# Reordering of start-up loads and constants, and sharing the last batch's normalisation among three engines

A Trainium2 kernel in raw Bass, reviewed for correctness before it was run.

## The reference

~~~python
import numpy as np
import jax
import jax.numpy as jnp
def _softmax(x, axis=-1):
    return jax.nn.softmax(x, axis=axis)
def _gelu(x):
    return jax.nn.gelu(x, approximate=True)
def _silu(x):
    return jax.nn.silu(x)
def _sigmoid(x):
    return jax.nn.sigmoid(x)
def _layernorm(x, axis=-1, eps=1e-05):
    m = jnp.mean(x, axis=axis, keepdims=True)
    v = jnp.var(x, axis=axis, keepdims=True)
    return (x - m) / jnp.sqrt(v + eps)
def _scatter_add(tgt, idx, src, axis=0):
    return tgt.at[idx].add(src)
def _segment_sum(src, seg, n):
    return jax.ops.segment_sum(src, seg, n)
kernel_name = 'mk_xattn_seq_d1_seqx_r2_dae718'
def setup_inputs(seed: int=0):
    np.random.seed(seed)
    _w = jnp.asarray
    def _rec_inputs():
        import jax
        import jax.numpy as jnp
        _rk = jax.random.key(seed)
        x = 7.22e-05 + 1 * jax.random.normal(jax.random.fold_in(_rk, 1), (32, 256, 2048), jnp.float32)
        _lenS = 256 - jax.random.randint(jax.random.fold_in(_rk, 7), (32,), 0, max(1, 256 // 4) + 1, jnp.int32)
        _lenS2 = 256 - jax.random.randint(jax.random.fold_in(_rk, 8), (32,), 0, max(1, 256 // 4) + 1, jnp.int32)
        _ctx_4096P = jax.random.normal(jax.random.fold_in(_rk, 11), (32, 16, 2048), jnp.float32)
        _ctx_4096c = jax.random.dirichlet(jax.random.fold_in(_rk, 511), 0.3 * jnp.ones((16,), jnp.float32), (32, 256))
        _ctx_4096t = jnp.einsum('bsk,bkd->bsd', _ctx_4096c, _ctx_4096P)
        _ctx_4096t = _ctx_4096t * jax.lax.rsqrt(jnp.mean(jnp.square(_ctx_4096t)) + 1e-12) * 0.953939
        ctx_4096 = 4.13588e-05 + 0.999923 * (_ctx_4096t + 0.3 * jax.random.normal(jax.random.fold_in(_rk, 611), (32, 256, 2048), jnp.float32))
        _validS = jnp.arange(256)[None, :] < _lenS[:, None]
        _validS2 = jnp.arange(256)[None, :] < _lenS2[:, None]
        _causal = jnp.tril(jnp.ones((256, 256), dtype=bool))
        mask_Bx1x4096_ff1 = jnp.where(jnp.ones((32, 1, 2048), dtype=bool), 1.0, 0.0).astype(jnp.float32)
        return (x, ctx_4096, mask_Bx1x4096_ff1)
    x, ctx_4096, mask_Bx1x4096_ff1 = _rec_inputs()
    def _L0_xattn_setup():
        import jax, jax.numpy as jnp
        import numpy as np
        NUM_HEADS = 8
        CHUNK = 64
        EPS = 1e-05
        NEG = -1000000000.0
        def _chunk_attn(q, k, v, masks, W_in, b_in, W_out, b_out):
            N, C, T = q.shape
            H, Dh = (NUM_HEADS, C // NUM_HEADS)
            nc = T // CHUNK
            Wq, Wk, Wv = jnp.split(W_in, 3, axis=0)
            bq, bk, bv = jnp.split(b_in, 3, axis=0)
            def proj(t, W, b):
                t = t.transpose(0, 2, 1) @ W.T + b
                return t.reshape(N, nc, CHUNK, H, Dh)
            qh = proj(q, Wq, bq)
            kh = proj(k, Wk, bk)
            vh = proj(v, Wv, bv)
            scale = 1.0 / jnp.sqrt(jnp.asarray(Dh, q.dtype))
            scores = jnp.einsum('bnqhd,bnkhd->bnhqk', qh, kh) * scale
            km = masks[:, 0, :].reshape(N, nc, CHUNK)
            scores = scores + jnp.where(km[:, :, None, None, :] > 0, 0.0, NEG)
            attn = jax.nn.softmax(scores, axis=-1)
            out = jnp.einsum('bnhqk,bnkhd->bnqhd', attn, vh).reshape(N, T, C)
            out = out @ W_out.T + b_out
            out = out.transpose(0, 2, 1) * masks
            return out
        key = jax.random.key(seed)
        ks = jax.random.split(key, 8)
        N, C, T = (4, 256, 2048)
        x = jax.random.normal(ks[0], (N, C, T), dtype=jnp.float32)
        q = jax.random.normal(ks[1], (N, C, T), dtype=jnp.float32)
        k = jax.random.normal(ks[2], (N, C, T), dtype=jnp.float32)
        v = jax.random.normal(ks[3], (N, C, T), dtype=jnp.float32)
        masks = jnp.ones((N, 1, T), dtype=jnp.float32)
        s = 1.0 / np.sqrt(C)
        W_in = jax.random.normal(ks[4], (3 * C, C), dtype=jnp.float32) * s
        b_in = jnp.zeros((3 * C,), dtype=jnp.float32)
        W_out = jax.random.normal(ks[5], (C, C), dtype=jnp.float32) * s
        b_out = jnp.zeros((C,), dtype=jnp.float32)
        return {'x': x, 'q': q, 'k': k, 'v': v, 'masks': masks, 'W_in': W_in, 'b_in': b_in, 'W_out': W_out, 'b_out': b_out}
    _L0_xattn_all = _L0_xattn_setup()
    _L0_xattn_in = {k: v for k, v in _L0_xattn_all.items() if k in ('W_in', 'b_in', 'W_out', 'b_out')}
    del _L0_xattn_all
    return {'x': x, 'ctx_4096': ctx_4096, 'mask_Bx1x4096_ff1': mask_Bx1x4096_ff1, 'L0_xattn_W_in': _L0_xattn_in['W_in'], 'L0_xattn_b_in': _L0_xattn_in['b_in'], 'L0_xattn_W_out': _L0_xattn_in['W_out'], 'L0_xattn_b_out': _L0_xattn_in['b_out']}
def reference(x, ctx_4096, mask_Bx1x4096_ff1, L0_xattn_W_in, L0_xattn_b_in, L0_xattn_W_out, L0_xattn_b_out):
    import jax
    import jax.numpy as jnp
    def _L0_xattn_ref(x, q, k, v, masks, W_in, b_in, W_out, b_out):
        import jax, jax.numpy as jnp
        import numpy as np
        NUM_HEADS = 8
        CHUNK = 64
        EPS = 1e-05
        NEG = -1000000000.0
        def _chunk_attn(q, k, v, masks, W_in, b_in, W_out, b_out):
            N, C, T = q.shape
            H, Dh = (NUM_HEADS, C // NUM_HEADS)
            nc = T // CHUNK
            Wq, Wk, Wv = jnp.split(W_in, 3, axis=0)
            bq, bk, bv = jnp.split(b_in, 3, axis=0)
            def proj(t, W, b):
                t = t.transpose(0, 2, 1) @ W.T + b
                return t.reshape(N, nc, CHUNK, H, Dh)
            qh = proj(q, Wq, bq)
            kh = proj(k, Wk, bk)
            vh = proj(v, Wv, bv)
            scale = 1.0 / jnp.sqrt(jnp.asarray(Dh, q.dtype))
            scores = jnp.einsum('bnqhd,bnkhd->bnhqk', qh, kh) * scale
            km = masks[:, 0, :].reshape(N, nc, CHUNK)
            scores = scores + jnp.where(km[:, :, None, None, :] > 0, 0.0, NEG)
            attn = jax.nn.softmax(scores, axis=-1)
            out = jnp.einsum('bnhqk,bnkhd->bnqhd', attn, vh).reshape(N, T, C)
            out = out @ W_out.T + b_out
            out = out.transpose(0, 2, 1) * masks
            return out
        out = _chunk_attn(q, k, v, masks, W_in, b_in, W_out, b_out) + x
        mu = jnp.mean(out, axis=2, keepdims=True)
        var = jnp.mean(jnp.square(out - mu), axis=2, keepdims=True)
        return (out - mu) * jax.lax.rsqrt(var + EPS)
    x = _L0_xattn_ref(x, ctx_4096, ctx_4096, ctx_4096, mask_Bx1x4096_ff1, L0_xattn_W_in, L0_xattn_b_in, L0_xattn_W_out, L0_xattn_b_out)
    return x
_drawn_inputs = setup_inputs
def setup_inputs(seed=0):
    import zlib
    import numpy as np
    out = dict(_drawn_inputs(seed))
    spreads = {'L0_xattn_b_in': (0.0, 0.484), 'L0_xattn_b_out': (0.0, 0.8)}
    factors = {}
    for name, (base, spread) in spreads.items():
        noise = np.random.default_rng([zlib.crc32(name.encode()), seed]).standard_normal(out[name].shape)
        drawn = base * np.exp(spread * noise) if base else spread * noise
        out[name] = jnp.asarray(drawn.astype(out[name].dtype))
    for name, factor in factors.items():
        out[name] = (out[name] * factor).astype(out[name].dtype)
    return out
~~~

## The kernel before

This version passed the check below.

~~~python
from contextlib import ExitStack
import concourse.bass as bass
from concourse import mybir
F32 = mybir.dt.float32
F32R = mybir.dt.float32r
BF16 = mybir.dt.bfloat16
ALU = mybir.AluOpType
ACT = mybir.ActivationFunctionType
AX_X = mybir.AxisListType.X
P = 128
BATCHES, C, T = 32, 256, 2048
HEADS, DH, CHUNK = 8, 32, 64
HALVES = C // P
ROWS = P // DH
BLOCK = 512
BLOCKS = T // BLOCK
TPB = BLOCK // P
UNIT = 256
UPB = BLOCK // UNIT
UNITS = T // UNIT
CPU = UNIT // CHUNK
SQ = 32
V_RING = 3
TPU = UNIT // P
SLOTS = ROWS * CPU
EPS = 1e-5
SCALE = DH ** -0.5
BIG = 2.0 ** 80
def attention_kernel(nc, x, ctx_in, mask, w_in_t, b_in, w_out_t, b_out, out):
    stack = ExitStack()
    with stack:
        def sb(name, shape, dt):
            return stack.enter_context(nc.sbuf_tensor(name, shape, dt))
        def banks(name, n):
            return stack.enter_context(nc.psum_tensor(name, [P, n, 512], F32))
        def sem(name):
            return stack.enter_context(nc.semaphore(name))
        ctx_raw = sb("ctx_raw", [P, BLOCKS, HALVES, BLOCK], F32)
        x_raw = sb("x_raw", [P, 2, HALVES, BLOCK], F32)
        mask_all = sb("mask_all", [P, BLOCKS, BLOCK], F32)
        y = sb("y", [P, 2, HALVES, BLOCKS, BLOCK], F32)
        w_hi = sb("w_hi", [P, HALVES, 3 * C], F32R)
        w_lo = sb("w_lo", [P, HALVES, 3 * C], F32R)
        wo_hi = sb("wo_hi", [P, HALVES, C], F32R)
        wo_lo = sb("wo_lo", [P, HALVES, C], F32R)
        b_cols = sb("b_cols", [P, 6], F32)
        bo_cols = sb("bo_cols", [P, HALVES], F32)
        b_final = sb("b_final", [P, HALVES], F32)
        ones_row = sb("ones_row", [P, CHUNK], BF16)
        minus_half = sb("minus_half", [P, HALVES], F32)
        ctx_hi = sb("ctx_hi", [P, 2, HALVES, BLOCK], F32R)
        ctx_lo = sb("ctx_lo", [P, 2, HALVES, BLOCK], F32R)
        q_f = sb("q_f", [P, 2, HALVES, BLOCK], F32)
        k_f = sb("k_f", [P, 2, HALVES, BLOCK], F32)
        v_f = sb("v_f", [P, V_RING, UPB, TPU, C], F32)
        v_x = sb("v_x", [P, V_RING, UPB, TPU, P], F32)
        neg_rows = sb("neg_rows", [P, 2, BLOCK], BF16)
        row_max = sb("row_max", [P, SLOTS], F32)
        prob = sb("prob", [P, 2, ROWS, CPU, CHUNK], F32)
        sums = sb("sums", [P, SLOTS], F32)
        recip = sb("recip", [P, 2, SLOTS], F32)
        squares = sb("squares", [P, 2, 2, SLOTS, SQ], F32)
        prob_t = sb("prob_t", [P, 2, 2, SLOTS, SQ], F32)
        o_hi = sb("o_hi", [P, 2, UPB, HALVES, UNIT], F32R)
        o_lo = sb("o_lo", [P, 2, UPB, HALVES, UNIT], F32R)
        o_f = sb("o_f", [P, HALVES, UNIT], F32)
        stats = sb("stats", [P, HALVES, BLOCKS, 6], F32)
        mean_var = sb("mean_var", [P, HALVES, 2], F32)
        var_eps = sb("var_eps", [P, HALVES], F32)
        rstd = sb("rstd", [P, HALVES], F32)
        shift = sb("shift", [P, HALVES], F32)
        w_raw = y[:, 0, 0, :, :].rearrange("p a b -> p (a b)")[:, 0:HALVES * 3 * C].rearrange(
            "p (h n) -> p h n", h=HALVES)
        wo_raw = y[:, 0, 0, :, :].rearrange("p a b -> p (a b)")[:, HALVES * 3 * C:HALVES * 4 * C].rearrange(
            "p (h n) -> p h n", h=HALVES)
        proj_bank = banks("proj_bank", 2)
        score_bank = banks("score_bank", 4)
        o_bank = banks("o_bank", 2)
        w_loaded = sem("w_loaded")
        ctx_loaded = [sem(f"ctx_loaded{j}") for j in range(BLOCKS)]
        mask_loaded = [sem(f"mask_loaded{j}") for j in range(BLOCKS)]
        x_loaded = [sem(f"x_loaded{j}") for j in range(2)]
        out_stored = [[sem(f"out_stored{i}{j}") for j in range(BLOCKS)] for i in range(2)]
        pool_const = sem("pool_const")
        dve_const = sem("dve_const")
        pe_const = sem("pe_const")
        ctx_hi_done = sem("ctx_hi_done")
        ctx_lo_done = sem("ctx_lo_done")
        q_proj = sem("q_proj")
        k_proj = sem("k_proj")
        v_proj = sem("v_proj")
        out_proj = sem("out_proj")
        q_f_done = sem("q_f_done")
        k_f_done = sem("k_f_done")
        v_f_done = sem("v_f_done")
        v_moved = [sem(f"v_moved{i}") for i in range(V_RING)]
        neg_done = sem("neg_done")
        rows_done = sem("rows_done")
        max_done = sem("max_done")
        less_done = sem("less_done")
        exp_done = sem("exp_done")
        sums_done = sem("sums_done")
        recip_done = sem("recip_done")
        norm_done = sem("norm_done")
        turned = sem("turned")
        squares_copied = sem("squares_copied")
        moved = [sem(f"moved{u}") for u in range(UNITS)]
        pv_done = sem("pv_done")
        o_hi_done = sem("o_hi_done")
        o_f_done = sem("o_f_done")
        o_lo_done = [sem("o_lo_done0"), sem("o_lo_done1")]
        y_done = sem("y_done")
        added = sem("added")
        stats_done = sem("stats_done")
        mean_done = sem("mean_done")
        rstd_done = sem("rstd_done")
        shift_done = sem("shift_done")
        z_done = sem("z_done")
        block = stack.enter_context(nc.Block())
        def count(B, per, n):
            return B * per + n
        def there(B, n, per):
            return 0 <= per * B + n < per * BATCHES
        def unit_there(B, u):
            return there(B, u, UNITS)
        def block_there(B, n):
            return there(B, n, BLOCKS)
        def batch_there(B, n=0):
            return there(B, n, 1)
        def wait(eng, semaphore, value):
            if value > 0:
                eng.wait_ge(semaphore, value)
        rows = score_bank[:, :, 0:UNIT].rearrange("p r (c k) -> p r c k", k=CHUNK)
        o_units = o_bank[:, :, 0:UNIT]
        def slots(a):
            return a.rearrange("p (r c) -> p r c", c=CPU).unsqueeze(3).broadcast_to([P, ROWS, CPU, CHUNK])
        def batches(steps):
            for B in range(-1, BATCHES + 2):
                steps(B)
        @block.sync
        def _(sp):
            sp.dma_start(w_raw, w_in_t.rearrange("(h p) n -> p h n", p=P)).then_inc(w_loaded, 16)
            sp.dma_start(wo_raw, w_out_t.rearrange("(h p) n -> p h n", p=P)).then_inc(w_loaded, 16)
            sp.dma_start(b_cols[:, :], b_in).then_inc(w_loaded, 16)
            sp.dma_start(bo_cols[:, :], b_out).then_inc(w_loaded, 16)
            def load_ctx(n):
                if not block_there(0, n):
                    return
                wait(sp, ctx_lo_done, 2 * (n - BLOCKS + 1))
                sp.dma_start(ctx_raw[:, n % BLOCKS, :, :],
                             ctx_in[bass.ds(n // BLOCKS, 1), :, n % BLOCKS * BLOCK:(n % BLOCKS + 1) * BLOCK].rearrange(
                                 "b (f p) t -> p (b f) t", p=P)).then_inc(ctx_loaded[n % BLOCKS], 16)
            def load_mask(n):
                if not block_there(0, n):
                    return
                wait(sp, y_done, 2 * (n - BLOCKS + 1))
                sp.dma_start(mask_all[:, n % BLOCKS, :],
                             mask[bass.ds(n // BLOCKS, 1), :, n % BLOCKS * BLOCK:(n % BLOCKS + 1) * BLOCK].rearrange(
                                 "b a t -> (b a) t").broadcast_to([P, BLOCK])).then_inc(mask_loaded[n % BLOCKS], 16)
            def load_x(n):
                if not block_there(0, n):
                    return
                wait(sp, added, 2 * (n - 1))
                sp.dma_start(x_raw[:, n % 2, :, :],
                             x[bass.ds(n // BLOCKS, 1), :, n % BLOCKS * BLOCK:(n % BLOCKS + 1) * BLOCK].rearrange(
                                 "b (f p) t -> p (b f) t", p=P)).then_inc(x_loaded[n % 2], 16)
            def store(n):
                if not block_there(0, n):
                    return
                batch, j = n // BLOCKS, n % BLOCKS
                sp.wait_ge(z_done, 2 * n + 2)
                sp.dma_start(out[bass.ds(batch, 1), :, j * BLOCK:(j + 1) * BLOCK].rearrange(
                    "b (f p) t -> p (b f) t", p=P), y[:, batch % 2, :, j, :]).then_inc(out_stored[batch % 2][j], 16)
            def move_values(n):
                if not block_there(0, n):
                    return
                sp.wait_ge(v_f_done, 2 * (n + 1))
                wait(sp, pv_done, UPB * (n - V_RING + 1))
                for f in range(HALVES):
                    there, here = slice((1 - f) * CHUNK, (2 - f) * CHUNK), slice(f * CHUNK, (f + 1) * CHUNK)
                    sp.dma_start(v_x[here, n % V_RING, :, :, :].rearrange("p h t n -> p (h t) n"),
                                 v_f[there, n % V_RING, :, :, f * P:(f + 1) * P].rearrange(
                                     "p h t n -> p (h t) n")).then_inc(v_moved[n % V_RING], 16)
            def move_probs(B, u):
                if not unit_there(B, u):
                    return
                sp.wait_ge(squares_copied, count(B, UNITS, u + 1))
                for f in range(HALVES):
                    for a in range(2):
                        b = 1 - a
                        source = slice(f * CHUNK + a * SQ, f * CHUNK + (a + 1) * SQ)
                        target = slice(f * CHUNK + b * SQ, f * CHUNK + (b + 1) * SQ)
                        sp.dma_start(prob_t[target, u % 2, a, :, :],
                                     squares[source, u % 2, b, :, :]).then_inc(moved[u], 16)
            for n in range(BLOCKS):
                load_ctx(n)
                if n < 2:
                    load_mask(n)
            for n in range(2):
                load_x(n)
                load_mask(n + 2)
            def steps(B):
                for u in range(UNITS):
                    j, h = BLOCKS * B + u // UPB, u % UPB
                    if h == 1:
                        if j >= 2:
                            load_mask(j + 2)
                        move_values(j + 1)
                        if j >= -2:
                            load_ctx(j + 6)
                    elif j >= 3:
                        load_x(j - 1)
                    store(BLOCKS * (B - 1) + u - 6 if u >= 6 else BLOCKS * (B - 2) + u + 2 if u < 2 else -1)
                    move_probs(B, u)
            batches(steps)
            for i in range(2):
                for j in range(BLOCKS):
                    sp.wait_ge(out_stored[i][j], 16 * BATCHES // 2)
        @block.tensor
        def _(pe):
            pe.wait_ge(w_loaded, 64)
            for f in range(HALVES):
                for h in range(HALVES):
                    last = pe.matmul(o_bank[:, 1, f:f + 1], wo_raw[:, h, f * P:(f + 1) * P],
                                     b_cols[:, 4 + h:5 + h], start=(h == 0), stop=(h == 1))
            last.then_inc(pe_const, 1)
            def project_qk(B, n, f, proj, col):
                terms = [(w_hi, ctx_hi), (w_lo, ctx_hi), (w_hi, ctx_lo)]
                for a, (w, c) in enumerate(terms):
                    for h in range(HALVES):
                        last = pe.matmul(proj_bank[:, f, :], w[:, h, col + f * P:col + (f + 1) * P],
                                         c[:, n % 2, h, :], start=(a == 0 and h == 0), stop=(a == 2 and h == 1))
                last.then_inc(proj, 1)
            def project_q(B, n, f):
                if not block_there(B, n):
                    return
                pe.wait_ge(k_f_done, count(B, 2 * BLOCKS, 2 * n + f + 1))
                project_qk(B, n, f, q_proj, 0)
            def project_k(B, n, f):
                if not block_there(B, n):
                    return
                if f == 0:
                    pe.wait_ge(ctx_hi_done, count(B, 2 * BLOCKS, 2 * (n + 1)))
                    pe.wait_ge(ctx_lo_done, count(B, 2 * BLOCKS, 2 * (n + 1)))
                if block_there(B, n - 1):
                    pe.wait_ge(v_f_done, count(B, 2 * BLOCKS, 2 * (n - 1) + f + 1))
                project_qk(B, n, f, k_proj, C)
            def project_v(B, n, f):
                if not block_there(B, n):
                    return
                if block_there(B, n - 3):
                    pe.wait_ge(y_done, count(B, 2 * BLOCKS, 2 * (n - 3) + f + 1))
                else:
                    pe.wait_ge(q_f_done, count(B, 2 * BLOCKS, 2 * n + f + 1))
                for t in range(2):
                    terms = [(ctx_hi, w_hi), (ctx_hi, w_lo), (ctx_lo, w_hi)]
                    for a, (c, w) in enumerate(terms):
                        for h in range(HALVES):
                            tok = (2 * f + t) * P
                            last = pe.matmul(proj_bank[:, f, t * C:(t + 1) * C], c[:, n % 2, h, tok:tok + P],
                                             w[:, h, 2 * C:3 * C], start=(a == 0 and h == 0),
                                             stop=(a == 2 and h == 1))
                last.then_inc(v_proj, 1)
            def project_out(B, m, f):
                if not block_there(B, m):
                    return
                if f == 0:
                    pe.wait_ge(o_hi_done, count(B, UNITS, UPB * (m + 1)))
                if block_there(B, m + 3):
                    pe.wait_ge(q_f_done, count(B, 2 * BLOCKS, 2 * (m + 3) + f + 1))
                elif block_there(B, m + 2):
                    pe.wait_ge(v_f_done, count(B, 2 * BLOCKS, 2 * (m + 2) + f + 1))
                else:
                    pe.wait_ge(y_done, count(B, 2 * BLOCKS, 2 * (m - 1) + f + 1))
                terms = [(wo_hi, o_hi), (wo_lo, o_hi), (wo_hi, o_lo)]
                for a, (w, o) in enumerate(terms):
                    if f == 0 and a == 2:
                        for h in range(UPB):
                            pe.wait_ge(o_lo_done[h], count(B, BLOCKS, m + 1))
                    for h in range(HALVES):
                        last = pe.matmul(proj_bank[:, f, :], w[:, h, f * P:(f + 1) * P], o[:, m % 2, :, h, :],
                                         start=(a == 0 and h == 0), stop=(a == 2 and h == 1))
                last.then_inc(out_proj, 1)
            def scores(B, u):
                if not unit_there(B, u):
                    return
                j, h = u // UPB, u % UPB
                if h == 0:
                    pe.wait_ge(neg_done, count(B, BLOCKS, j + 1))
                    pe.wait_ge(q_f_done, count(B, 2 * BLOCKS, 2 * (j + 1)))
                    pe.wait_ge(k_f_done, count(B, 2 * BLOCKS, 2 * (j + 1)))
                wait(pe, less_done, count(B, UNITS, u))
                for r in range(ROWS):
                    masked = neg_rows[r * DH:r * DH + 1, j % 2, h * UNIT:(h + 1) * UNIT]
                    for f in range(HALVES):
                        pe.matmul(score_bank[f * CHUNK:(f + 1) * CHUNK, r, 0:UNIT], ones_row[r * DH:r * DH + 1, :],
                                  masked, start=True, stop=False, skip_group_check=True)
                for c in range(CPU):
                    tokens = slice(h * UNIT + c * CHUNK, h * UNIT + (c + 1) * CHUNK)
                    for r in range(ROWS):
                        head = slice(r * DH, (r + 1) * DH)
                        for f in range(HALVES):
                            last = pe.matmul(score_bank[f * CHUNK:(f + 1) * CHUNK, r, c * CHUNK:(c + 1) * CHUNK],
                                             q_f[head, j % 2, f, tokens], k_f[head, j % 2, f, tokens], start=False,
                                             stop=(c == CPU - 1), skip_group_check=True)
                last.then_inc(rows_done, 1)
            def probs_times_v(B, u):
                if not unit_there(B, u):
                    return
                j, h = u // UPB, u % UPB
                n = BLOCKS * B + j
                pe.wait_ge(v_f_done, 2 * n + h + 1)
                pe.wait_ge(v_moved[n % V_RING], 32 * (n // V_RING + 1))
                if h == 0:
                    wait(pe, o_lo_done[1], n)
                else:
                    pe.wait_ge(o_f_done, n + 1)
                pe.wait_ge(moved[u % UNITS], 64 * (n // BLOCKS + 1))
                for c in range(CPU):
                    for r in range(ROWS):
                        for f in range(HALVES):
                            keys = slice(f * CHUNK, (f + 1) * CHUNK)
                            at = (f * P if c % 2 == f else 0) + r * DH
                            values = (v_f if c % 2 == f else v_x)[keys, n % V_RING, h, c // 2, at:at + DH]
                            last = pe.matmul(o_bank[r * DH:(r + 1) * DH, f, c * CHUNK:(c + 1) * CHUNK], values,
                                             prob_t[keys, u % 2, :, r * CPU + c, :],
                                             start=True, stop=True, skip_group_check=True)
                last.then_inc(pv_done, 1)
            pe.wait_ge(dve_const, 5)
            pe.wait_ge(pool_const, 2)
            def steps(B):
                for u in range(UNITS):
                    j, h = u // UPB, u % UPB
                    scores(B, u + 1)
                    for f in range(HALVES):
                        if h == 0:
                            project_out(B, j - 2, f)
                        else:
                            project_k(B, j + 2, f)
                    probs_times_v(B, u - 2)
                    for f in range(HALVES):
                        if h == 0:
                            project_v(B, j + 1, f)
                        else:
                            project_q(B, j + 2, f)
            batches(steps)
        @block.scalar
        def _(act):
            def split_ctx(B, n, part):
                if not block_there(B, n):
                    return
                if part == 0:
                    act.wait_ge(ctx_loaded[n % BLOCKS], count(B, 16, 16 * (n // BLOCKS + 1)))
                    wait(act, v_proj, count(B, 2 * BLOCKS, 2 * (n - 1)))
                tokens = slice(part * UNIT, (part + 1) * UNIT)
                act.activation(ctx_hi[:, n % 2, :, tokens], ctx_raw[:, n % BLOCKS, :, tokens],
                               ACT.Copy).then_inc(ctx_hi_done, 1)
            def exponentials(B, u):
                if not unit_there(B, u):
                    return
                act.wait_ge(less_done, count(B, UNITS, u + 1))
                part = prob[:, u % 2, :, :, :].rearrange("p r c k -> p (r c k)")
                act.activation(part, part, ACT.Exp, scale=SCALE).then_inc(exp_done, 1)
            def high_attention(B, u):
                if not unit_there(B, u):
                    return
                m, h = u // UPB, u % UPB
                act.wait_ge(pv_done, count(B, UNITS, u + 1))
                if h == 0:
                    wait(act, out_proj, count(B, 2 * BLOCKS, 2 * (m - 1)))
                act.activation(o_hi[:, m % 2, h, :, :], o_units, ACT.Copy).then_inc(o_hi_done, 1)
            def copy_attention(B, u):
                if not unit_there(B, u):
                    return
                wait(act, o_lo_done[0], count(B, BLOCKS, u // UPB))
                act.activation(o_f[:, :, :], o_units, ACT.Copy).then_inc(o_f_done, 1)
            def copy_squares(B, u):
                if not unit_there(B, u):
                    return
                act.wait_ge(turned, count(B, UNITS, u + 1))
                wait(act, pv_done, count(B, UNITS, u - 1))
                act.activation(prob_t[:, u % 2, :, :, :].rearrange("p a n q -> p (a n q)"),
                               squares[:, u % 2, :, :, :].rearrange("p b n q -> p (b n q)"),
                               ACT.Copy).then_inc(squares_copied, 1)
            def queries(B, n, f):
                if not block_there(B, n):
                    return
                act.wait_ge(q_proj, count(B, 2 * BLOCKS, 2 * n + f + 1))
                act.activation(q_f[:, n % 2, f, :], proj_bank[:, f, :], ACT.Identity,
                               bias=b_cols[:, f:f + 1]).then_inc(q_f_done, 1)
            def keys(B, n, f):
                if not block_there(B, n):
                    return
                act.wait_ge(k_proj, count(B, 2 * BLOCKS, 2 * n + f + 1))
                wait(act, rows_done, count(B, UNITS, UPB * (n - 1)))
                act.activation(k_f[:, n % 2, f, :], proj_bank[:, f, :], ACT.Identity,
                               bias=b_cols[:, 2 + f:3 + f]).then_inc(k_f_done, 1)
            def values(B, n, h):
                if not block_there(B, n):
                    return
                act.wait_ge(v_proj, count(B, 2 * BLOCKS, 2 * n + h + 1))
                wait(act, pv_done, count(B, UNITS, UPB * (n - V_RING + 1)))
                act.activation(v_f[:, (BLOCKS * B + n) % V_RING, h, :, :].rearrange("p t n -> p (t n)"),
                               proj_bank[:, h, :], ACT.Copy).then_inc(v_f_done, 1)
            def normalise(n, f):
                if not block_there(0, n):
                    return
                batch, j = n // BLOCKS, n % BLOCKS
                if j == 0 and f == 0:
                    act.wait_ge(rstd_done, batch + 1)
                    act.wait_ge(shift_done, batch + 1)
                part = y[:, batch % 2, f, j, :]
                act.activation(part, part, ACT.Identity, bias=shift[:, f:f + 1],
                               scale=rstd[:, f:f + 1]).then_inc(z_done, 1)
            def steps(B):
                for u in range(UNITS):
                    j, h = u // UPB, u % UPB
                    done = BLOCKS * (B - 1) + u - 5 if u >= 5 else BLOCKS * (B - 2) + 3 if u == 0 else -1
                    normalise(done, 0)
                    if h == 0:
                        split_ctx(B, j + 2, 1)
                    else:
                        split_ctx(B, j + 3, 0)
                        keys(B, j + 2, 0)
                    exponentials(B, u + 1)
                    if h == 1:
                        keys(B, j + 2, 1)
                    high_attention(B, u - 2)
                    if h == 0:
                        copy_attention(B, u - 2)
                    normalise(done, 1)
                    copy_squares(B, u)
                    for f in range(HALVES):
                        if h == 0:
                            values(B, j + 1, f)
                        else:
                            queries(B, j + 2, f)
            batches(steps)
        @block.gpsimd
        def _(pool):
            pool.memset(minus_half[:, :], -0.5).then_inc(pool_const, 1)
            pool.memset(ones_row[:, :], 1.0).then_inc(pool_const, 1)
            pool.wait_ge(pool_const, 2)
            def divide(B, u):
                if not unit_there(B, u):
                    return
                pool.wait_ge(recip_done, count(B, UNITS, u + 1))
                part = prob[:, u % 2, :, :, :]
                pool.tensor_tensor(part, part, slots(recip[:, u % 2, :]), ALU.mult).then_inc(norm_done, 1)
            def low_ctx(B, n, part):
                if not block_there(B, n):
                    return
                pool.wait_ge(ctx_hi_done, count(B, 2 * BLOCKS, 2 * n + part + 1))
                tokens = slice(part * UNIT, (part + 1) * UNIT)
                pool.tensor_tensor(ctx_lo[:, n % 2, :, tokens], ctx_raw[:, n % BLOCKS, :, tokens],
                                   ctx_hi[:, n % 2, :, tokens].bitcast(F32), ALU.subtract).then_inc(ctx_lo_done, 1)
            def add_residual(B, m, f):
                if not block_there(B, m):
                    return
                pool.wait_ge(y_done, count(B, 2 * BLOCKS, 2 * m + f + 1))
                if f == 0:
                    pool.wait_ge(x_loaded[m % 2], count(B, 16 * BLOCKS // 2, 16 * (m // 2 + 1)))
                part = y[:, (B + m // BLOCKS) % 2, f, m % BLOCKS, :]
                pool.tensor_tensor(part, part, x_raw[:, m % 2, f, :], ALU.add).then_inc(added, 1)
            def reciprocal_std(B):
                if not batch_there(B, -1):
                    return
                pool.wait_ge(mean_done, count(B, 2, 0))
                pool.tensor_tensor(rstd[:, :], var_eps[:, :], minus_half[:, :], ALU.pow).then_inc(rstd_done, 1)
            def masked_keys(B, n):
                if not block_there(B, n):
                    return
                pool.wait_ge(mask_loaded[n % BLOCKS], count(B, 16, 16 * (n // BLOCKS + 1)))
                wait(pool, rows_done, count(B, UNITS, UPB * (n - 1)))
                pool.tensor_scalar(neg_rows[:, n % 2, :], mask_all[:, n % BLOCKS, :], 0.0, -BIG, ALU.is_le,
                                   ALU.mult).then_inc(neg_done, 1)
            def low_attention(B, u):
                if not unit_there(B, u):
                    return
                m = u // UPB
                pool.wait_ge(o_f_done, count(B, BLOCKS, m + 1))
                pool.tensor_tensor(o_lo[:, m % 2, 0, :, :], o_f[:, :, :], o_hi[:, m % 2, 0, :, :].bitcast(F32),
                                   ALU.subtract).then_inc(o_lo_done[0], 1)
            def steps(B):
                for u in range(UNITS):
                    j, h = u // UPB, u % UPB
                    if u == 4:
                        reciprocal_std(B)
                    if h == 0:
                        low_ctx(B, j + 2, 1)
                        masked_keys(B, j + 1)
                        low_attention(B, u - 2)
                    else:
                        add_residual(B, j - 2, 0)
                        add_residual(B, j - 2, 1)
                        low_ctx(B, j + 3, 0)
                    divide(B, u + 1)
            batches(steps)
        @block.vector
        def _(dve):
            dve.wait_ge(w_loaded, 64)
            dve.tensor_copy(w_hi[:, :, :], w_raw).then_inc(dve_const, 1)
            dve.tensor_copy(wo_hi[:, :, :], wo_raw).then_inc(dve_const, 1)
            dve.wait_ge(dve_const, 2)
            dve.tensor_tensor(w_lo[:, :, :], w_raw, w_hi[:, :, :].bitcast(F32), ALU.subtract).then_inc(dve_const, 1)
            dve.tensor_tensor(wo_lo[:, :, :], wo_raw, wo_hi[:, :, :].bitcast(F32), ALU.subtract).then_inc(dve_const, 1)
            dve.wait_ge(pe_const, 1)
            dve.tensor_tensor(b_final[:, :], o_bank[:, 1, 0:HALVES], bo_cols[:, :], ALU.add).then_inc(dve_const, 1)
            dve.wait_ge(dve_const, 5)
            def less_maximum(B, u):
                if not unit_there(B, u):
                    return
                dve.wait_ge(rows_done, count(B, UNITS, u + 1))
                dve.tensor_reduce(row_max[:, :].rearrange("p (r c) -> p r c", c=CPU), rows, AX_X,
                                  ALU.max).then_inc(max_done, 1)
                dve.wait_ge(max_done, count(B, UNITS, u + 1))
                dve.tensor_tensor(prob[:, u % 2, :, :, :], rows, slots(row_max[:, :]),
                                  ALU.subtract).then_inc(less_done, 1)
            def reciprocal_sums(B, u):
                if not unit_there(B, u):
                    return
                dve.wait_ge(exp_done, count(B, UNITS, u + 1))
                dve.tensor_reduce(sums[:, :], prob[:, u % 2, :, :, :].rearrange("p r c k -> p (r c) k"),
                                  AX_X, ALU.add).then_inc(sums_done, 1)
                wait(dve, norm_done, count(B, UNITS, u - 1))
                dve.wait_ge(sums_done, count(B, UNITS, u + 1))
                dve.reciprocal(recip[:, u % 2, :], sums[:, :]).then_inc(recip_done, 1)
            def turn(B, u):
                if not unit_there(B, u):
                    return
                dve.wait_ge(norm_done, count(B, UNITS, u + 1))
                if unit_there(B, u - 2):
                    dve.wait_ge(moved[(u - 2) % UNITS], 64 * (B + (u - 2) // UNITS + 1))
                dve.transpose(squares[:, u % 2, :, :, :], prob[:, u % 2, :, :, :].rearrange(
                    "p r c (b j) -> p b (r c) j", j=SQ)).then_inc(turned, 1)
            def low_attention(B, u):
                if not unit_there(B, u):
                    return
                m = u // UPB
                dve.wait_ge(o_hi_done, count(B, UNITS, u + 1))
                dve.tensor_tensor(o_lo[:, m % 2, 1, :, :], o_units, o_hi[:, m % 2, 1, :, :].bitcast(F32),
                                  ALU.subtract).then_inc(o_lo_done[1], 1)
            def output(B, m, f):
                if not block_there(B, m):
                    return
                dve.wait_ge(out_proj, count(B, 2 * BLOCKS, 2 * m + f + 1))
                if f == 0:
                    dve.wait_ge(mask_loaded[m % BLOCKS], count(B, 16, 16 * (m // BLOCKS + 1)))
                batch, j = B + m // BLOCKS, m % BLOCKS
                wait(dve, out_stored[batch % 2][j], 16 * (batch // 2))
                dve.scalar_tensor_tensor(out=y[:, batch % 2, f, j, :], in0=proj_bank[:, f, :],
                                         scalar=b_final[:, f:f + 1], in1=mask_all[:, m % BLOCKS, :],
                                         op0=ALU.add, op1=ALU.mult).then_inc(y_done, 1)
            def statistics(B, m):
                if not block_there(B, m):
                    return
                for f in range(HALVES):
                    dve.wait_ge(added, count(B, 2 * BLOCKS, 2 * m + f + 1))
                    dve.bn_stats(stats[:, f, m % BLOCKS, :],
                                 y[:, (B + m // BLOCKS) % 2, f, m % BLOCKS, :]).then_inc(stats_done, 1)
            def mean_and_variance(B):
                if not batch_there(B, -1):
                    return
                dve.wait_ge(stats_done, count(B, 2 * BLOCKS, 0))
                for f in range(HALVES):
                    last = dve.bn_aggr(mean_var[:, f, :], stats[:, f, :, :].rearrange("p j s -> p (j s)"))
                last.then_inc(mean_done, 1)
                dve.wait_ge(mean_done, count(B, 2, -1))
                dve.tensor_scalar(var_eps[:, :], mean_var[:, :, 1], EPS, None, ALU.add).then_inc(mean_done, 1)
            def mean_shift(B):
                if not batch_there(B, -1):
                    return
                dve.wait_ge(rstd_done, B)
                dve.scalar_tensor_tensor(out=shift[:, :], in0=mean_var[:, :, 0], scalar=-1.0, in1=rstd[:, :],
                                         op0=ALU.mult, op1=ALU.mult).then_inc(shift_done, 1)
            def steps(B):
                for u in range(UNITS):
                    j, h = u // UPB, u % UPB
                    less_maximum(B, u + 1)
                    if h == 0:
                        output(B, j - 2, 0)
                        output(B, j - 2, 1)
                    turn(B, u)
                    if h == 1:
                        statistics(B, j - 2)
                        if u == 3:
                            mean_and_variance(B)
                    reciprocal_sums(B, u + 1)
                    if h == 1:
                        low_attention(B, u - 2)
                    if u == 4:
                        mean_shift(B)
            batches(steps)
def kernel(x, ctx_4096, mask_Bx1x4096_ff1, L0_xattn_W_in, L0_xattn_b_in, L0_xattn_W_out, L0_xattn_b_out):
    import numpy as np
    import concourse.bacc as bacc
    from concourse.bass_utils import run_bass_kernel_spmd
    arrays = {
        "x": np.ascontiguousarray(x),
        "ctx": np.ascontiguousarray(ctx_4096),
        "mask": np.ascontiguousarray(mask_Bx1x4096_ff1),
        "w_in_t": np.ascontiguousarray(np.asarray(L0_xattn_W_in).T),
        "b_in": np.ascontiguousarray(np.asarray(L0_xattn_b_in).reshape(-1, P).T),
        "w_out_t": np.ascontiguousarray(np.asarray(L0_xattn_W_out).T),
        "b_out": np.ascontiguousarray(np.asarray(L0_xattn_b_out).reshape(-1, P).T),
    }
    nc = bacc.Bacc("TRN2", target_bir_lowering=False, num_devices=1)
    args = [nc.dram_tensor(name, a.shape, mybir.dt.from_np(a.dtype), kind="ExternalInput").ap()
            for name, a in arrays.items()]
    out = nc.dram_tensor("out", (BATCHES, C, T), F32, kind="ExternalOutput").ap()
    attention_kernel(nc, *args, out)
    return run_bass_kernel_spmd(nc, [arrays], core_ids=[0]).results[0]["out"]
~~~

## The change

The change shortens the two ends of the kernel, where the pipeline is not yet full or is running dry. At the start, the first context block and the input weights are loaded ahead of the output weights. VectorE forms half of the first context remainder, and TensorE computes the folded output bias later, once the first projections are under way. At the end, ScalarE no longer normalises all of the last batch: VectorE takes two of its eight pieces and GpSimd takes one, with new semaphores telling the stores when those pieces are ready.

~~~diff
--- before.py
+++ after.py
@@ -76,8 +76,9 @@
         proj_bank = banks("proj_bank", 2)
         score_bank = banks("score_bank", 4)
         o_bank = banks("o_bank", 2)
         w_loaded = sem("w_loaded")
+        wo_loaded = sem("wo_loaded")
         ctx_loaded = [sem(f"ctx_loaded{j}") for j in range(BLOCKS)]
         mask_loaded = [sem(f"mask_loaded{j}") for j in range(BLOCKS)]
         x_loaded = [sem(f"x_loaded{j}") for j in range(2)]
         out_stored = [[sem(f"out_stored{i}{j}") for j in range(BLOCKS)] for i in range(2)]
@@ -85,8 +86,9 @@
         dve_const = sem("dve_const")
         pe_const = sem("pe_const")
         ctx_hi_done = sem("ctx_hi_done")
         ctx_lo_done = sem("ctx_lo_done")
+        ctx_lo_first = sem("ctx_lo_first")
         q_proj = sem("q_proj")
         k_proj = sem("k_proj")
         v_proj = sem("v_proj")
         out_proj = sem("out_proj")
@@ -115,8 +117,10 @@
         mean_done = sem("mean_done")
         rstd_done = sem("rstd_done")
         shift_done = sem("shift_done")
         z_done = sem("z_done")
+        z_vector = sem("z_vector")
+        z_gpsimd = sem("z_gpsimd")
         block = stack.enter_context(nc.Block())
         def count(B, per, n):
             return B * per + n
         def there(B, n, per):
@@ -138,16 +142,14 @@
             for B in range(-1, BATCHES + 2):
                 steps(B)
         @block.sync
         def _(sp):
-            sp.dma_start(w_raw, w_in_t.rearrange("(h p) n -> p h n", p=P)).then_inc(w_loaded, 16)
-            sp.dma_start(wo_raw, w_out_t.rearrange("(h p) n -> p h n", p=P)).then_inc(w_loaded, 16)
-            sp.dma_start(b_cols[:, :], b_in).then_inc(w_loaded, 16)
-            sp.dma_start(bo_cols[:, :], b_out).then_inc(w_loaded, 16)
             def load_ctx(n):
                 if not block_there(0, n):
                     return
-                wait(sp, ctx_lo_done, 2 * (n - BLOCKS + 1))
+                wait(sp, ctx_lo_done, 2 * (n - BLOCKS + 1) - 1)
+                if n == BLOCKS:
+                    sp.wait_ge(ctx_lo_first, 1)
                 sp.dma_start(ctx_raw[:, n % BLOCKS, :, :],
                              ctx_in[bass.ds(n // BLOCKS, 1), :, n % BLOCKS * BLOCK:(n % BLOCKS + 1) * BLOCK].rearrange(
                                  "b (f p) t -> p (b f) t", p=P)).then_inc(ctx_loaded[n % BLOCKS], 16)
             def load_mask(n):
@@ -167,9 +169,16 @@
             def store(n):
                 if not block_there(0, n):
                     return
                 batch, j = n // BLOCKS, n % BLOCKS
-                sp.wait_ge(z_done, 2 * n + 2)
+                if batch < BATCHES - 1:
+                    sp.wait_ge(z_done, 2 * n + 2)
+                else:
+                    sp.wait_ge(z_done, 2 * BLOCKS * batch + (j + 1 if j < 3 else BLOCKS + 1))
+                    if j < 2:
+                        sp.wait_ge(z_vector, j + 1)
+                    elif j == 2:
+                        sp.wait_ge(z_gpsimd, 1)
                 sp.dma_start(out[bass.ds(batch, 1), :, j * BLOCK:(j + 1) * BLOCK].rearrange(
                     "b (f p) t -> p (b f) t", p=P), y[:, batch % 2, :, j, :]).then_inc(out_stored[batch % 2][j], 16)
             def move_values(n):
                 if not block_there(0, n):
@@ -191,12 +200,18 @@
                         source = slice(f * CHUNK + a * SQ, f * CHUNK + (a + 1) * SQ)
                         target = slice(f * CHUNK + b * SQ, f * CHUNK + (b + 1) * SQ)
                         sp.dma_start(prob_t[target, u % 2, a, :, :],
                                      squares[source, u % 2, b, :, :]).then_inc(moved[u], 16)
-            for n in range(BLOCKS):
-                load_ctx(n)
-                if n < 2:
-                    load_mask(n)
+            load_ctx(0)
+            sp.dma_start(w_raw, w_in_t.rearrange("(h p) n -> p h n", p=P)).then_inc(w_loaded, 16)
+            sp.dma_start(b_cols[:, :], b_in).then_inc(w_loaded, 16)
+            load_mask(0)
+            load_ctx(1)
+            sp.dma_start(wo_raw, w_out_t.rearrange("(h p) n -> p h n", p=P)).then_inc(wo_loaded, 16)
+            sp.dma_start(bo_cols[:, :], b_out).then_inc(wo_loaded, 16)
+            load_mask(1)
+            load_ctx(2)
+            load_ctx(3)
             for n in range(2):
                 load_x(n)
                 load_mask(n + 2)
             def steps(B):
@@ -217,14 +232,16 @@
                 for j in range(BLOCKS):
                     sp.wait_ge(out_stored[i][j], 16 * BATCHES // 2)
         @block.tensor
         def _(pe):
-            pe.wait_ge(w_loaded, 64)
-            for f in range(HALVES):
-                for h in range(HALVES):
-                    last = pe.matmul(o_bank[:, 1, f:f + 1], wo_raw[:, h, f * P:(f + 1) * P],
-                                     b_cols[:, 4 + h:5 + h], start=(h == 0), stop=(h == 1))
-            last.then_inc(pe_const, 1)
+            def output_bias():
+                pe.wait_ge(w_loaded, 32)
+                pe.wait_ge(wo_loaded, 32)
+                for f in range(HALVES):
+                    for h in range(HALVES):
+                        last = pe.matmul(o_bank[:, 1, f:f + 1], wo_raw[:, h, f * P:(f + 1) * P],
+                                         b_cols[:, 4 + h:5 + h], start=(h == 0), stop=(h == 1))
+                last.then_inc(pe_const, 1)
             def project_qk(B, n, f, proj, col):
                 terms = [(w_hi, ctx_hi), (w_lo, ctx_hi), (w_hi, ctx_lo)]
                 for a, (w, c) in enumerate(terms):
                     for h in range(HALVES):
@@ -240,9 +257,11 @@
                 if not block_there(B, n):
                     return
                 if f == 0:
                     pe.wait_ge(ctx_hi_done, count(B, 2 * BLOCKS, 2 * (n + 1)))
-                    pe.wait_ge(ctx_lo_done, count(B, 2 * BLOCKS, 2 * (n + 1)))
+                    pe.wait_ge(ctx_lo_done, count(B, 2 * BLOCKS, 2 * (n + 1)) - 1)
+                    if BLOCKS * B + n == 0:
+                        pe.wait_ge(ctx_lo_first, 1)
                 if block_there(B, n - 1):
                     pe.wait_ge(v_f_done, count(B, 2 * BLOCKS, 2 * (n - 1) + f + 1))
                 project_qk(B, n, f, k_proj, C)
             def project_v(B, n, f):
@@ -264,8 +283,10 @@
             def project_out(B, m, f):
                 if not block_there(B, m):
                     return
                 if f == 0:
+                    if BLOCKS * B + m == 0:
+                        pe.wait_ge(dve_const, 5)
                     pe.wait_ge(o_hi_done, count(B, UNITS, UPB * (m + 1)))
                 if block_there(B, m + 3):
                     pe.wait_ge(q_f_done, count(B, 2 * BLOCKS, 2 * (m + 3) + f + 1))
                 elif block_there(B, m + 2):
@@ -310,8 +331,10 @@
                 j, h = u // UPB, u % UPB
                 n = BLOCKS * B + j
                 pe.wait_ge(v_f_done, 2 * n + h + 1)
                 pe.wait_ge(v_moved[n % V_RING], 32 * (n // V_RING + 1))
+                if n == 0:
+                    pe.wait_ge(dve_const, 5)
                 if h == 0:
                     wait(pe, o_lo_done[1], n)
                 else:
                     pe.wait_ge(o_f_done, n + 1)
@@ -325,9 +348,9 @@
                             last = pe.matmul(o_bank[r * DH:(r + 1) * DH, f, c * CHUNK:(c + 1) * CHUNK], values,
                                              prob_t[keys, u % 2, :, r * CPU + c, :],
                                              start=True, stop=True, skip_group_check=True)
                 last.then_inc(pv_done, 1)
-            pe.wait_ge(dve_const, 5)
+            pe.wait_ge(dve_const, 2)
             pe.wait_ge(pool_const, 2)
             def steps(B):
                 for u in range(UNITS):
                     j, h = u // UPB, u % UPB
@@ -337,8 +360,10 @@
                             project_out(B, j - 2, f)
                         else:
                             project_k(B, j + 2, f)
                     probs_times_v(B, u - 2)
+                    if B < 0 and u == 6:
+                        output_bias()
                     for f in range(HALVES):
                         if h == 0:
                             project_v(B, j + 1, f)
                         else:
@@ -405,8 +430,10 @@
             def normalise(n, f):
                 if not block_there(0, n):
                     return
                 batch, j = n // BLOCKS, n % BLOCKS
+                if batch == BATCHES - 1 and f == 1 and j < 3:
+                    return
                 if j == 0 and f == 0:
                     act.wait_ge(rstd_done, batch + 1)
                     act.wait_ge(shift_done, batch + 1)
                 part = y[:, batch % 2, f, j, :]
@@ -447,9 +474,9 @@
                 pool.wait_ge(recip_done, count(B, UNITS, u + 1))
                 part = prob[:, u % 2, :, :, :]
                 pool.tensor_tensor(part, part, slots(recip[:, u % 2, :]), ALU.mult).then_inc(norm_done, 1)
             def low_ctx(B, n, part):
-                if not block_there(B, n):
+                if not block_there(B, n) or (BLOCKS * B + n == 0 and part == 1):
                     return
                 pool.wait_ge(ctx_hi_done, count(B, 2 * BLOCKS, 2 * n + part + 1))
                 tokens = slice(part * UNIT, (part + 1) * UNIT)
                 pool.tensor_tensor(ctx_lo[:, n % 2, :, tokens], ctx_raw[:, n % BLOCKS, :, tokens],
@@ -473,8 +500,12 @@
                 pool.wait_ge(mask_loaded[n % BLOCKS], count(B, 16, 16 * (n // BLOCKS + 1)))
                 wait(pool, rows_done, count(B, UNITS, UPB * (n - 1)))
                 pool.tensor_scalar(neg_rows[:, n % 2, :], mask_all[:, n % BLOCKS, :], 0.0, -BIG, ALU.is_le,
                                    ALU.mult).then_inc(neg_done, 1)
+            def normalise_last():
+                pool.wait_ge(shift_done, BATCHES)
+                part = y[:, (BATCHES - 1) % 2, 1, 2, :]
+                pool.tensor_scalar(part, part, rstd[:, 1:2], shift[:, 1:2], ALU.mult, ALU.add).then_inc(z_gpsimd, 1)
             def low_attention(B, u):
                 if not unit_there(B, u):
                     return
                 m = u // UPB
@@ -485,11 +516,16 @@
                 for u in range(UNITS):
                     j, h = u // UPB, u % UPB
                     if u == 4:
                         reciprocal_std(B)
+                        if B == BATCHES:
+                            normalise_last()
                     if h == 0:
+                        if B < 0:
+                            masked_keys(B, j + 1)
                         low_ctx(B, j + 2, 1)
-                        masked_keys(B, j + 1)
+                        if B >= 0:
+                            masked_keys(B, j + 1)
                         low_attention(B, u - 2)
                     else:
                         add_residual(B, j - 2, 0)
                         add_residual(B, j - 2, 1)
@@ -497,13 +533,18 @@
                     divide(B, u + 1)
             batches(steps)
         @block.vector
         def _(dve):
-            dve.wait_ge(w_loaded, 64)
+            dve.wait_ge(w_loaded, 32)
             dve.tensor_copy(w_hi[:, :, :], w_raw).then_inc(dve_const, 1)
+            dve.wait_ge(dve_const, 1)
+            dve.tensor_tensor(w_lo[:, :, :], w_raw, w_hi[:, :, :].bitcast(F32), ALU.subtract).then_inc(dve_const, 1)
+            dve.wait_ge(ctx_hi_done, 2)
+            dve.tensor_tensor(ctx_lo[:, 0, :, UNIT:BLOCK], ctx_raw[:, 0, :, UNIT:BLOCK],
+                              ctx_hi[:, 0, :, UNIT:BLOCK].bitcast(F32), ALU.subtract).then_inc(ctx_lo_first, 1)
+            dve.wait_ge(wo_loaded, 32)
             dve.tensor_copy(wo_hi[:, :, :], wo_raw).then_inc(dve_const, 1)
-            dve.wait_ge(dve_const, 2)
-            dve.tensor_tensor(w_lo[:, :, :], w_raw, w_hi[:, :, :].bitcast(F32), ALU.subtract).then_inc(dve_const, 1)
+            dve.wait_ge(dve_const, 3)
             dve.tensor_tensor(wo_lo[:, :, :], wo_raw, wo_hi[:, :, :].bitcast(F32), ALU.subtract).then_inc(dve_const, 1)
             dve.wait_ge(pe_const, 1)
             dve.tensor_tensor(b_final[:, :], o_bank[:, 1, 0:HALVES], bo_cols[:, :], ALU.add).then_inc(dve_const, 1)
             dve.wait_ge(dve_const, 5)
@@ -572,25 +613,35 @@
                     return
                 dve.wait_ge(rstd_done, B)
                 dve.scalar_tensor_tensor(out=shift[:, :], in0=mean_var[:, :, 0], scalar=-1.0, in1=rstd[:, :],
                                          op0=ALU.mult, op1=ALU.mult).then_inc(shift_done, 1)
+            def normalise_last():
+                dve.wait_ge(shift_done, BATCHES)
+                for j in range(2):
+                    part = y[:, (BATCHES - 1) % 2, 1, j, :]
+                    dve.tensor_scalar(part, part, rstd[:, 1:2], shift[:, 1:2], ALU.mult, ALU.add).then_inc(z_vector, 1)
             def steps(B):
                 for u in range(UNITS):
                     j, h = u // UPB, u % UPB
                     less_maximum(B, u + 1)
                     if h == 0:
                         output(B, j - 2, 0)
                         output(B, j - 2, 1)
                     turn(B, u)
+                    ending = B == BATCHES
+                    if h == 1 and ending:
+                        low_attention(B, u - 2)
                     if h == 1:
                         statistics(B, j - 2)
                         if u == 3:
                             mean_and_variance(B)
                     reciprocal_sums(B, u + 1)
-                    if h == 1:
+                    if h == 1 and not ending:
                         low_attention(B, u - 2)
                     if u == 4:
                         mean_shift(B)
+                        if ending:
+                            normalise_last()
             batches(steps)
 def kernel(x, ctx_4096, mask_Bx1x4096_ff1, L0_xattn_W_in, L0_xattn_b_in, L0_xattn_W_out, L0_xattn_b_out):
     import numpy as np
     import concourse.bacc as bacc
~~~

## The check

The check is the build for the chip, then a run in the instruction-level simulator with its race detector on. The run must end, and the outputs must be finite and agree with the reference within bounds. The ways it can end:

A. it passes
B. a data race: two accesses to the same memory (SBUF, PSUM or DRAM) that nothing orders, a PSUM bank conflict among them
C. a semaphore race: a wait that different increments can meet, or an increment or clear that is not ordered with a wait and can change what the wait sees
D. deadlock or hang: instructions wait on each other for ever, whether the build finds the cycle, the simulator stops, or the run times out
E. NaN or inf turns up in an output or on the way
F. wrong values: finite, but they differ from the reference by more than the check allows
G. a read of memory that was never written or still holds another tile's data, or an access out of bounds
H. the build refuses the kernel: no space, an operand or instruction that the hardware rules do not allow, or a check of the builder such as low-precision accumulation
I. the chip stops the program with an error

## The review, before the run

**Weights and constants.** `w_loaded` now covers `w_raw` and `b_cols`, and `wo_loaded` covers `wo_raw` and `bo_cols`. Every wait is for the full 32. `dve_const` now counts `w_hi`=1, `w_lo`=2, `wo_hi`=3, `wo_lo`=4, `b_final`=5. TensorE's opening `pe.wait_ge(dve_const, 2)` covers exactly what projections k, q and v read. The first `project_out` and both units with `n == 0` in `probs_times_v` wait for 5. ScalarE reads `b_cols` after `k_proj` or `q_proj`, which follow `dve_const` 2 and so `w_loaded` 32.

**Late `output_bias`.** It runs once, at B=-1, u=6. `b_final` waits for `pe_const`, and the next write to `o_bank` is unit 0 at B=0, u=2, behind `dve_const` 5. The bank therefore has no overlapping access. `wo_raw` aliases `y[:, 0, 0]`. VectorE first writes that area in `output`, after `pe_const` and after its own weight reads.

**Start-up deadlock.** VectorE stalls in its preamble until TensorE reaches u=6.
- Before that point TensorE needs `ctx_hi_done` 2 (ScalarE, u=3 and u=4), `ctx_lo_done` 1 (GpSimd, u=3) and `ctx_lo_first` (VectorE, before its `pe_const` wait). It also needs `k_f_done` (ScalarE, u=5).
- None of these needs a later VectorE step. ScalarE first needs `less_done` at u=7.
- The sync engine has issued both weight loads before its first blocking wait, so there is no cycle.

**Context remainder counts.** GpSimd skips only block 0, part 1, so after block n `ctx_lo_done` stands at 2(n+1)-1.
- `project_k` waits for 1, 3, 5 and so on, plus `ctx_lo_first` for block 0.
- `load_ctx(4)` waits for 1 and `ctx_lo_first`; `load_ctx(5)` waits for 3; `load_ctx(8)` waits for 9. Each matches the slot being reused.
- Loads 0 to 3 compute negative values, so they do not wait.
- ScalarE overwrites `ctx_hi` slot 0 for block 2 after `v_proj` 2. That follows TensorE's `ctx_lo_first` wait, so VectorE's read is finished. The same chain orders GpSimd's later write to `ctx_lo` slot 0.

**Last batch.** `z_done` stands at 248 after 31 batches. Batch 31 adds one each for j=0, 1 and 2, then two for j=3.
- The stores wait for 249, 250, 251 and 253, which is what the new expression gives.
- `z_vector` is 1 then 2 for j=0 and 1, and `z_gpsimd` is 1 for j=2. All eight pieces are written exactly once.

**In-place normalisation.** This is the place that deserves the least trust, because GpSimd rewrites `y` that it wrote itself in `add_residual` and that VectorE read in `bn_stats`.
- `pool.wait_ge(shift_done, BATCHES)` closes both. `shift_done` 32 follows VectorE's waits on `rstd_done` 32, on `stats_done` 256 and on the `added` counts up to 256.
- VectorE waits for `shift_done` 32 before reading its own `shift`.
- GpSimd signals `rstd_done` before blocking on `shift_done`, so this is not a cycle.
- No later batch rewrites `rstd`, `shift` or that half of `y`.

**VectorE order at the end.** At B=32, u=1, `low_attention` for unit 255 now precedes `statistics` for block 126. It needs `o_hi_done` 256, which comes from `pv_done` 256 and does not depend on those statistics. TensorE's last `project_out` still gets `o_lo_done[1]` 128.

**Early `masked_keys`.** For B<0 only block 0 is affected. It waits for `mask_loaded[0]` 16, and its `rows_done` count is negative, so moving it is harmless.

**Operands and numerics.** The two scalars of each new `tensor_scalar` are fp32 `[P, 1]` columns. Input and output are the same fp32 SBUF range. Multiply by `rstd` then add `shift` is the same affine map that ScalarE applied. The new `ctx_lo` subtraction has the same dtypes as the existing `w_lo` one. Four more semaphores bring the total to about 68, against the 256 on the core, of which some are reserved.

Chances: A 91%, B 3%, C 1%, D 2%, E 0.5%, F 1%, G 0.5%, H 1%, I 0%.

Forecast: A.

## The result

The version passed the check. It also gave the right result on a Trainium2 chip.

## Which parts matter

Each of these was run through the same check:

- the change without its part at lines 142 to 198 (from `sp.dma_start(w_raw, w_in_t.rearrange("(h p) n -> p h n", p=P)).then_in`) of the kernel before: failed with a semaphore race ("SemaphoreRace: DVE (I-39729) waits for semaphore $100 w_loaded >= 32, which can be met by SP (I-52) (incremented it to 16), SP (I-53) (incremented it to 32) and also by SP (I-54) (incremented it to 48), SP (I-55) (incremented it to 64): on hardware the wait may pass after either.")
- the change without its part at lines 451 to 505 (from `if not block_there(B, n):`) of the kernel before: deadlocked ("DeadlockException: Deadlock detected! / simulate(): machine quiescent with 27 timeline(s) still parked — deadlock: /   core 0 I-2876: parked on SemWait { wait: SyncWait { sync_type: semaphore, id: 121, ant_name: Some("dve_const"), wait_mode: sem_ge_imm, wait_value: Some(2), wait_reg: None }, receive_overhead_ns: 12 }")

## Why

The change holds because each count that moved was moved on both sides, and each new writer or reader received a wait of its own.

**Weight loads.** `w_loaded` is now raised only by the loads of `w_raw` and `b_cols`, and `wo_loaded` only by those of `wo_raw` and `bo_cols`. Every wait on either is for 32, the full total, so only both loads together can meet it. The first run with a part left out shows the alternative. With the old sync program, four loads raise `w_loaded`, while VectorE waits for 32. The tool reports that SP I-52 and I-53 can meet the wait "and also" I-54 and I-55. VectorE could then read `w_raw` before it had landed.

**Both ends of the handshake.** The second run left out lines 451 to 505. These hold the GpSimd changes and, at 501 to 505, VectorE's preamble.
- In code order, VectorE first reaches the old `dve.wait_ge(w_loaded, 64)`, ahead of its first increment of `dve_const`. TensorE reaches `pe.wait_ge(dve_const, 2)` ahead of its steps.
- TensorE waits for VectorE, and VectorE waits for 64 where the new sync program gives only 32.
- The message prints one parked wait, on `dve_const` for 2, and names no engine. By the code it must be TensorE's, since VectorE's own old wait for 2 stands behind the 64.

**Constants out of order.** VectorE now makes `w_hi` and `w_lo` first, so `dve_const` 2 means the input weights are split. That is all that projections q, k and v need of these constants. The first `project_out` and the units with `n == 0` wait for 5. With the old order of copies, 2 would have meant `w_hi` and `wo_hi`, and not `w_lo` (the second run kept that order, but by the code it never reached the copies).

**Late bias.** `output_bias` runs at B=-1, u=6, and VectorE cannot pass `dve.wait_ge(pe_const, 1)` before then. TensorE reaches it because what stands before it needs only `dve_const` 2, `pool_const` 2, the context splits, `ctx_lo_first` and ScalarE's copies. VectorE raises `ctx_lo_first` before it waits on `pe_const`. Placing that subtraction after the wait would close a cycle: `project_k` at u=5 would wait for VectorE, and VectorE for TensorE at u=6 (not run).

**First context block.** GpSimd skips one of its halves, so `ctx_lo_done` runs one lower for the rest of the kernel. `project_k` and `load_ctx` both subtract 1. `ctx_lo_first` covers the missing half in `project_k` for block 0 and in `load_ctx(4)`. Without `if n == BLOCKS:`, the load into slot 0 would be ordered after GpSimd's half of the read but not after VectorE's (not run).

**Last batch.** ScalarE skips three pieces, so `z_done` goes from 248 to 249, 250, 251 and 253. `store` waits for exactly these, plus `z_vector` 1 and 2 and `z_gpsimd` 1. Keeping `2 * n + 2` would ask for 254 at store 126 and 256 at store 127, and `z_done` ends at 253 (the first run kept it, but failed on the semaphore race). The in-place writes by VectorE and GpSimd follow `shift_done` 32. That increment itself follows the residual additions and the statistics.

**Not settled.** Each left-out part was large, and each failed on the weight handshake. The runs therefore do not test the `ctx_lo_done` offset, `store`, `normalise_last` or the moved `low_attention` separately; those rest on the counts and on the full version passing. No timing is shown.

## On a chip

This version also gave the right result on a Trainium2 chip, so what remains open is what that result does not cover, such as other arrival orders of the loads, and whether the kernel became faster, which nothing shown measures. The arrival order matters because the Trainium skill's page on DMA bandwidth and descriptors says that transfers in flight on one semaphore can together fill an intermediate count. The waits for the full 32 in the code close that for the weight loads.

## The review in hindsight

The review was right. The deciding step for the weights was "Every wait is for the full 32", together with its list of what each value of `dve_const` now means. Both runs with a part left out failed on this handshake: one by a wait that other loads could meet, the other, by the code, by a VectorE wait for 64 that nothing would satisfy.

The start-up trace was also sound. It placed `ctx_lo_first` before VectorE's `pe_const` wait and found no earlier TensorE step that needs a later VectorE step. Its totals for `ctx_lo_done` and `z_done` agree with the code when counted again.

It named GpSimd's in-place normalisation as the place to trust least. No run isolated that place, so the evidence neither supports nor contradicts the ranking. What the runs do show is that, with either of these two parts left out, the weight handshake failed first.

## What to carry to other kernels

When the loads behind one semaphore are split or reordered, check that every wait asks for the full total of the loads that may have been issued on it by that point with no wait for the earlier ones between them. A smaller value can be met by the wrong transfers, and a value above all that is ever issued on it is never met. Change the issuing engine and every waiting engine together, since in the two runs here updating one side alone gave a semaphore race in one and a deadlock in the other.
